# A change to a kernel

A Trainium2 kernel in raw Bass. Each change is traced through the code before it is run; then its result is given, and at the end why.

## The inputs

From the reference program:

~~~python
kernel_name = 'mk_vit_tower_d1_tok_img1024_r4_1e751f'
~~~

The reference program's inputs, by name, type and shape:

~~~text
x: float32 [2, 1, 1024, 256]
L0_tok_W1: float32 [256, 128]
L0_tok_b1: float32 [128]
L0_tok_W2: float32 [128, 1]
L0_tok_b2: float32 [1]
L0_attn_W_kv: float32 [256, 64]
L0_attn_g_kv: float32 [64]
L0_attn_W_kdec: float32 [64, 256]
L0_attn_W_vdec: float32 [64, 256]
L0_attn_W_q: float32 [256, 128]
L0_attn_W_qdec: float32 [128, 256]
L0_attn_W_krope: float32 [256, 512]
L0_attn_W_qrope: float32 [128, 512]
L0_attn_W_o: float32 [256, 256]
L0_ffn_gate_weight: float32 [8, 256]
L0_ffn_gate_up_proj: float32 [8, 512, 256]
L0_ffn_down_proj: float32 [8, 256, 256]
L0_ffn_similarity_matrix: float32 [8, 8]
~~~

## The kernel

This version passes the check below. Parts that the changes do not touch are left out, as marked.

~~~python
from contextlib import ExitStack
import concourse.bass as bass
from concourse import mybir
F32 = mybir.dt.float32
F32R = mybir.dt.float32r
BF16 = mybir.dt.bfloat16
ALU = mybir.AluOpType
ACT = mybir.ActivationFunctionType
AX = mybir.AxisListType
P = 128
B, T, D = 2, 1024, 256
TT = B * T // P
BT = T // P
DC = D // P
HEADS, CON, ROPE = 16, 16, 32
HD = CON + ROPE
J = 4
G = HEADS // J
# ... lines 19 to 24 stand in the diff
NW = B * T // W
BIG = float(2 ** 100)
LOWEST = -3.0e38
class Chain:
    def __init__(self, eng, sem, base=0):
        self.eng, self.sem, self.base, self.n = eng, sem, base, 0
    def did(self, ins):
        self.n += 1
        ins.then_inc(self.sem, 1)
        return ins
    def settle(self):
        self.eng.wait_ge(self.sem, self.base + self.n)
def head_start(eng, *sems):
    for s in sems:
        eng.sem_inc(s, 1)
def three(pe, out, stat, mov, first=True, last=True):
    (sh, sl), (mh, ml) = stat, mov
    pe.matmul(out, sh, mh, start=first, stop=False)
# ... lines 43 to 45 left out
PREPARE = [(stage, int(n)) for stage, n in (event.split(":") for event in """
    sums:0 sums:1 norm:0 sums:2 norm:1 turn:0 sums:3 norm:2 turn:1 norm:3 rank:0 turn:2
    rank:1 rms:0 turn:3 rank:2 rms:1 stack:0 rank:3 rms:2 stack:1 rms:3 stack:2 stack:3""".split())]
def prepare(nc, d, k):
    with ExitStack() as ctx:
        def sb(name, shape, dt=F32):
            return ctx.enter_context(nc.sbuf_tensor(name, shape, dt))
        def sem(name):
            return ctx.enter_context(nc.semaphore(name))
        xT = sb("xT", [P, DC, B * T])
# ... lines 56 to 60 left out
        hid = sb("hid", [P, 2, W])
# ... lines 62 to 87 left out
        xT_in, x_in = ([sem(f"{name}{n}") for n in range(NW)] for name in ("xT_in", "x_in"))
        tok_w_in, low_w_in, dec_w_in, tab_in = (sem(n) for n in (
            "tok_w_in", "low_w_in", "dec_w_in", "tab_in"))
        hid_ps, hid_ready, en_ps = sem("hid_ps"), sem("hid_ready"), sem("en_ps")
        diff_ready, exp_ready, var_ready, sd_ready = (sem(n) for n in ("diff_ready", "exp_ready", "var_ready", "sd_ready"))
        xn_ready, turned, xn_turned = (sem(n) for n in ("xn_ready", "turned", "xn_turned"))
        const_ready, kv_ps, kv_sq, kv_mean, kv_sd = (sem(n) for n in (
            "const_ready", "kv_ps", "kv_sq", "kv_mean", "kv_sd"))
        qc_ps, qc_ready = sem("qc_ps"), sem("qc_ready")
        kvn_ready, kv_turned, kv_hi, kv_split = sem("kvn_ready"), sem("kv_turned"), sem("kv_hi"), sem("kv_split")
        dve_step, pool_step = sem("dve_step"), sem("pool_step")
        wt_ready, h_weighted, kvn_read = sem("wt_ready"), sem("h_weighted"), sem("kvn_read")
        with nc.Block() as block:
            @block.sync
            def _(sp):
                sp.dma_start(w1[:], d["W1"].rearrange("(c p) h -> p c h", p=P)).then_inc(tok_w_in, 16)
                for n in range(NW):
                    sp.dma_start(xT[:, :, n * W:(n + 1) * W],
                                 d["xT"].rearrange("(c p) n -> p c n", p=P)[:, :, n * W:(n + 1) * W]).then_inc(xT_in[n], 16)
                    if n == 0:
                        sp.dma_start(b1[:], d["b1"].rearrange("(p a) -> p a", a=1)).then_inc(tok_w_in, 16)
                        sp.dma_start(w2[:], d["W2"]).then_inc(tok_w_in, 16)
                        sp.dma_start(b2[:], d["b2"].rearrange("(p a) -> p a", a=1).to_broadcast([P, 1])).then_inc(tok_w_in, 16)
# ... lines 111 to 115 left out
                sp.dma_start(gkv[:], d["g_kv"].rearrange("(a r) -> a r", a=1).to_broadcast([P, KVR])).then_inc(low_w_in, 16)
                sp.dma_start(wkr[:], d["W_krope"].rearrange("(c p) n -> p c n", p=P)).then_inc(dec_w_in, 16)
                sp.dma_start(wqx[:, :, 0:J * ROPE], d["W_qrope"].rearrange("p (g n) -> p g n", g=G)).then_inc(dec_w_in, 16)
                sp.dma_start(wqx[:, :, J * ROPE:J * HD], d["W_qdec"].rearrange("p (g n) -> p g n", g=G)).then_inc(dec_w_in, 16)
                for r in range(2):
                    rows = slice(r * KVR, (r + 1) * KVR)
                    sp.dma_start(wkx[rows, :, 0:J * CON], d["W_kdec"].rearrange("p (g n) -> p g n", g=G)).then_inc(dec_w_in, 16)
                    sp.dma_start(wkx[rows, :, J * CON:], d["W_vdec"].rearrange("p (g n) -> p g n", g=G)).then_inc(dec_w_in, 16)
                sp.dma_start(k["cos"][:], d["cos"].rearrange("(t p) r -> p t r", p=P)).then_inc(tab_in, 16)
                sp.dma_start(k["sin"][:], d["sin"].rearrange("(t p) r -> p t r", p=P)).then_inc(tab_in, 16)
                sp.wait_ge(tab_in, 32)
            @block.gpsimd
            def _(pool):
# ... lines 129 to 145 left out
                for n in range(POOL_WEIGHTS, NW):
                    tiles = slice(4 * n, 4 * n + 4)
                    pool.wait_ge(x_in[n], 16)
                    pool.wait_ge(wt_ready, 1)
                    pool.tensor_tensor(k["h"][:, tiles, :], xin[:, tiles, :],
                                       wt[:, tiles].rearrange("p (t a) -> p t a", a=1).to_broadcast([P, 4, D]),
                                       ALU.mult).then_inc(h_weighted, 1)
# ... lines 153 to 163 left out
            def _(pe):
# ... lines 165 to 178 left out
                for stage, n in PREPARE:
                    if stage == "turn":
                        pe.wait_ge(xn_ready, 4 * n + 4)
                        for c in range(DC):
# ... lines 183 to 188 left out
                            last.then_inc(turned, 1)
# ... lines 190 to 215 left out
            def _(act):
# ... lines 217 to 224 left out
                for stage, n in PREPARE:
                    tiles = slice(4 * n, 4 * n + 4)
                    if stage == "norm":
                        act.wait_ge(var_ready, n + 1)
                        act.activation(sd[:, tiles], ve[:, tiles], ACT.Sqrt).then_inc(sd_ready, 1)
                    elif stage == "turn":
                        for c in range(DC):
                            m = n * DC + c
                            act.wait_ge(turned, m + 1)
                            act.activation(k["xn"][:, c, n * W:(n + 1) * W], ps[4 + m % 2][:], ACT.Copy).then_inc(xn_turned, 1)
                    elif stage == "rank":
# ... lines 236 to 239 left out
                        act.activation(k["qc"][:, n * W:(n + 1) * W], ps[n % 2][:], ACT.Copy).then_inc(qc_ready, 1)
                    elif stage == "rms":
                        act.wait_ge(kv_mean, n + 1)
                        act.activation(kvs[:, tiles], kvm[:, tiles], ACT.Sqrt).then_inc(kv_sd, 1)
                    elif stage == "stack":
# ... lines 245 to 247 left out
                        act.activation(kvhi[:, n % 2, :], ps[6 + n % 2][:], ACT.Copy).then_inc(kv_hi, 1)
            @block.vector
            def _(dve):
# ... lines 251 to 257 left out
                dve.tensor_tensor(de[:], en[:], en[:], ALU.subtract).then_inc(diff_ready, 1)
# ... lines 259 to 261 left out
                dve.tensor_tensor(wt[:], ex[:], rs[:], ALU.mult).then_inc(wt_ready, 1)
# ... lines 263 to 265 left out
                for stage, n in PREPARE:
                    tiles = slice(4 * n, 4 * n + 4)
                    if stage == "sums":
# ... lines 269 to 281 left out
                        dve.tensor_scalar(ve[:, tiles], mv[:, tiles, 1], 1e-5, None, ALU.add).then_inc(var_ready, 1)
                    elif stage == "norm":
                        dve.wait_ge(sd_ready, n + 1)
                        step.did(dve.reciprocal(rstd[:, tiles], sd[:, tiles]))
                        step.settle()
                        for t in range(4 * n, 4 * n + 4):
                            dve.tensor_scalar(xn[:, t, :], k["h"][:, t, :], mv[:, t, 0:1], rstd[:, t:t + 1],
                                              ALU.subtract, ALU.mult).then_inc(xn_ready, 1)
                    elif stage == "rank":
                        dve.wait_ge(kv_sq, n + 1)
                        step.did(dve.tensor_reduce(kvr[:, tiles], kvsq[:, tiles, :], AX.X, ALU.add))
                        step.settle()
                        dve.tensor_scalar(kvm[:, tiles], kvr[:, tiles], 1.0 / KVR, 1e-6, ALU.mult, ALU.add).then_inc(kv_mean, 1)
                    elif stage == "rms":
                        dve.wait_ge(kv_sd, n + 1)
                        step.did(dve.reciprocal(kvr[:, tiles], kvs[:, tiles]))
                        step.settle()
                        dve.tensor_tensor(
                            kvn[:, tiles, :], ps[2 + n % 2][:, 0:4 * KVR].rearrange("p (t r) -> p t r", r=KVR),
                            kvr[:, tiles].rearrange("p (t a) -> p t a", a=1).to_broadcast([P, 4, KVR]), ALU.mult).then_inc(kvn_read, 1)
                        dve.wait_ge(kvn_read, n + 1)
                        for r in range(2):
                            last = dve.tensor_tensor(kvd[:, tiles, r * KVR:(r + 1) * KVR], kvn[:, tiles, :],
                                                     gkv[:].rearrange("p (a r) -> p a r", a=1).to_broadcast([P, 4, KVR]), ALU.mult)
                        last.then_inc(kvn_ready, 1)
                    elif stage == "stack":
                        dve.wait_ge(kv_hi, n + 1)
                        dve.scalar_tensor_tensor(out=k["kv"][:, n * W:(n + 1) * W], in0=kvhi[:, n % 2, :].bitcast(F32),
                                                 scalar=lowrow[:, 0:1], in1=ps[6 + n % 2][:],
                                                 op0=ALU.mult, op1=ALU.add).then_inc(kv_split, 1)
def chunks():
    for t in range(BT):
        for ck in range(t // 4 + 1):
            yield t, ck, min(W, (t + 1) * P - ck * W)
def steps():
    for c in range(BT // 4):
        for kt in range(4 * c + 4):
            yield c, kt, max(0, kt - 4 * c) * P
CH = list(chunks())
ST = list(steps())
NC, NS = len(CH), len(ST)
# ... lines 323 to 329 stand in the diff
def slot(tiles):
    first, after = tiles
    order = """T0 S2 S3 V0 S4 S5 X0 X1 T1 S6 X2 X3 S7 P0 X4 X5 S8 X6 P1 X7 V1 S9 X8 X9
               P2 S10 X10 X11 V2 S11 M0 V3 N0 N1 O0"""
    for event in order.split():
        what, i = event[0], int(event[1:])
        if what != "P":
            yield what, i
        elif first + i < after:
            yield what, first + i
def slots(g, last):
    for b in range(B):
        half = g * 2 + b
        final = last and b == B - 1
        for j in range(J):
            more = not (final and j == J - 1)
            tiles = (0, 0) if final else TILES[j]
            ev = [e for e in slot(tiles) if more or e[0] not in "NTXM"]
            yield half * J + j, half, j, b, ev
def attention(nc, k):
    with ExitStack() as ctx:
        def sb(name, shape, dt=F32):
            return ctx.enter_context(nc.sbuf_tensor(name, shape, dt))
        def sem(name):
            return ctx.enter_context(nc.semaphore(name))
# ... lines 355 to 369 stand in the diff
        xn, qc, kv, vst, att = (k[n] for n in ("xn", "qc", "kv", "vst", "att"))
        ident, ident_b, mask_qk, mask_kq = (k[n] for n in ("ident", "ident_b", "mask_qk", "mask_kq"))
        prep = [ctx.enter_context(nc.psum_tensor(f"prep{i}", [P, W], F32)) for i in range(2)]
        mxp = [ctx.enter_context(nc.psum_tensor(f"mxp{i}", [P, W], F32)) for i in range(2)]
# ... lines 374 to 425 stand in the diff
                        pe.matmul(out[:, 0:J * ROPE], xn[:, c, tok], k["wkr"][:, c, cols], start=(c == 0), stop=(c == DC - 1))
# ... lines 427 to 447 stand in the diff
                    else:
                        pe.wait_ge(max_taken, 1 + hd * NC + (x - 1))
                    out = mxp[x % 2]
# ... lines 451 to 468 stand in the diff
                    if kt == 0:
                        pe.wait_ge((mrow_ready, mrow2_ready)[c], 1 + hd + 1)
                    if not (isinstance(hd, int) and hd * NS + u < 2):
                        pe.wait_ge(exp_done, 1 + hd * NS + (u - 1))
                    left = min(lo, W - FULL)
                    q = slice(c * W + left, (c + 1) * W)
                    key = slice(kt * P, (kt + 1) * P)
# ... lines 476 to 482 stand in the diff
                def values(hd, j, b, v):
                    if v == 0:
                        pe.wait_ge(o_taken, 1 + hd)
                    for u in range(*VALUES[v]):
                        c, kt, lo = ST[u]
                        pe.wait_ge(exp_done, 1 + hd * NS + (u + 1))
                        for i in range(lo // P, 4):
                            last = pe.matmul(acc[32 * i:32 * i + 32, c * P:(c + 1) * P], vst[:, b, kt, j, :],
                                             prob[:, u, i * P:(i + 1) * P], start=(kt == 0), stop=(kt == 4 * c + i))
                    last.then_inc(av_done, 1)
                def turn_output(hd):
                    pe.wait_ge(o_taken, 1 + hd + 1)
                    pe.wait_ge(att_ready, 1 + hd)
                    for c in range(2):
                        last = pe.transpose(otr[:, c * P:(c + 1) * P], osb[:, c * P:(c + 1) * P], ident[:])
                    last.then_inc(o_turned, 1)
                def group(g, last):
# ... lines 500 to 507 stand in the diff
                            elif what == "V":
                                values(hd, j, b, i)
                            elif what == "N":
                                score(hd + 1, nj % 2, i)
# ... lines 512 to 538 stand in the diff
                    group(g, False)
                group(G - 1, True)
            @block.scalar
            def _(act):
# ... lines 543 to 569 stand in the diff
                    if u < 2 and not (isinstance(hd, int) and hd == 0):
                        act.wait_ge(av_done, 1 + hd * NV - NV + 1)
                    elif u >= 2:
                        act.wait_ge(av_done, 1 + hd * NV)
                    act.activation(prob[:, u, lo:W], sc[u % 2][:, lo:W], ACT.Exp, scale=SCALE).then_inc(exp_done, 1)
                def group(g, last):
                    for hd, half, j, b, events in slots(g, last):
                        for what, i in events:
                            if what == "S":
                                exponential(hd, i)
                            elif what == "N":
                                exponential(hd + 1, i)
                            elif what == "T":
                                operands(hd + 1, (j + 1) % 2, i)
                            elif what == "M":
# ... lines 585 to 593 stand in the diff
                for u in range(2):
                    exponential(0, u)
                with act.Fori(0, G - 1) as g:
                    group(g, False)
# ... lines 598 to 634 stand in the diff
                    dve.tensor_copy(osb[:], acc[:, 0:2 * P]).then_inc(o_taken, 1)
                def divide(hd, g, j, b):
                    dve.wait_ge(o_turned, 1 + hd + 1)
                    o = otr[:, 0:BT * 32].rearrange("p (t r) -> p t r", t=BT)
                    dve.wait_ge(att_ready, 1 + hd)
                    dve.reciprocal(rcp[:], o[:, :, CON]).then_inc(o_step, 1)
                    dve.wait_ge(o_step, hd + 1)
                    dst = att[:, b * BT:(b + 1) * BT, bass.ds((g * J + j) * CON, CON)]
                    dve.tensor_tensor(dst, o[:, :, 0:CON],
                                      rcp[:].rearrange("p (t a) -> p t a", a=1).to_broadcast([P, BT, CON]),
                                      ALU.mult).then_inc(att_ready, 1)
                def group(g, last):
                    for hd, half, j, b, events in slots(g, last):
                        for what, i in events:
                            if what == "V" and i == NV - 1:
                                take_output(hd)
# ... lines 651 to 669 stand in the diff
                group(G - 1, True)
def experts(nc, d, k):
    with ExitStack() as ctx:
        def sb(name, shape, dt=F32):
            return ctx.enter_context(nc.sbuf_tensor(name, shape, dt))
        def sem(name):
            return ctx.enter_context(nc.semaphore(name))
        att, h, ident = k["att"], k["h"], k["ident"]
        wo = sb("wo", [P, DC, D])
        attT = sb("attT", [P, DC, B * T])
        stats = sb("stats2", [P, TT, 6])
        mv = sb("mv2", [P, TT, 2])
        ve = sb("ve2", [P, TT])
# ... lines 683 to 686 left out
        yh = sb("yh", [P, DC, B * T], F32R)
        yl = sb("yl", [P, DC, B * T], F32R)
        gw = sb("gw", [P, DC, 32])
        lgs = sb("lgs", [P, W])
# ... lines 691 to 696 left out
        sg = sb("sg", [P, 2, FC, W])
        hm = sb("hm", [P, 2, FC, W])
        hmh = sb("hmh", [P, 2, FC, W], F32R)
        hml = sb("hml", [P, 2, FC, W], F32R)
        R = {n: sb("r_" + n, [P, TT, E]) for n in ("lg", "ex", "p", "eq", "cd", "f1", "f2", "p2", "wd", "cb")}
        S = {n: sb("s_" + n, [P, TT]) for n in ("mx", "sum", "r", "m1", "m2", "c", "w1", "w2", "t")}
# ... lines 703 to 708 left out
        ps = [ctx.enter_context(nc.psum_tensor(f"pc{i}", [P, W], F32)) for i in range(8)]
        def quarter(i, r=0):
            return ps[4 + 2 * r + i // 2][:, (i % 2) * D:(i % 2 + 1) * D]
        (wo_in, gw_in, at_turned, at_ready, o_ps, h_ready, var_ready, sd_ready, xn_ready, y_turned, y_full, y_hi, y_lo,
         lg_ps, lg_max, ex_ready, pres_ready, pres_ps, cb_ready, w_split, gu_ps, sg_ready, hm_ready,
         hmh_ready, hml_ready, w_hi, dn_ps, acc_done, dve_step, pool_step, out_done, const2, gw_zero, gw_ready, lg_raw, lg_taken, prim_ready) = (sem(n) for n in (
# ... lines 715 to 719 left out
        ex_in = [sem(f"ex_in{u}") for u in range(2)]
        with nc.Block() as block:
            @block.sync
            def _(sp):
# ... lines 724 to 726 left out
                sp.dma_start(M["sim"][:].rearrange("p a b -> p (a b)"),
                             d["sim"].rearrange("a b -> (a b)").rearrange("(o n) -> o n", o=1).to_broadcast([P, E * E])).then_inc(gw_in, 16)
# ... lines 729 to 738 left out
            def _(pool):
                pool.memset(gw[:], 0.0).then_inc(gw_zero, 1)
                pool.iota(iot[:], pattern=[[-1, E]], base=E, channel_multiplier=0,
                          allow_small_or_imprecise_dtypes=True).then_inc(pool_step, 1)
                pool.memset(M["id"][:], 0.0).then_inc(pool_step, 1)
                pool.wait_ge(pool_step, 2)
# ... lines 745 to 748 left out
                def low_weights(e, u):
                    pool.wait_ge(w_hi, e + 1)
                    pool.tensor_tensor(gul[:, u], gu[:, u], guh[:, u].bitcast(F32), ALU.subtract)
                    pool.tensor_tensor(dnl[:, u], dn[:, u], dnh[:, u].bitcast(F32), ALU.subtract).then_inc(w_split, 1)
                low_weights(0, 0)
                for n in range(NW):
                    for c in range(DC):
                        cols = slice(n * W, (n + 1) * W)
                        pool.wait_ge(y_hi, n * DC + (c + 1))
                        pool.tensor_tensor(yl[:, c, cols], yT[:, c, cols], yh[:, c, cols].bitcast(F32), ALU.subtract).then_inc(y_lo, 1)
# ... lines 759 to 763 left out
            def _(pe):
# ... lines 765 to 781 left out
                def turn(n):
                    pe.wait_ge(xn_ready, 4 * n + 4)
                    for c in range(DC):
                        m = n * DC + c
                        if m >= 2:
                            pe.wait_ge(y_hi, m - 1)
                        for i in range(4):
                            last = pe.transpose(ps[6 + m % 2][:, i * P:(i + 1) * P], xn[:, 4 * n + i, c * P:(c + 1) * P], ident[:])
                        last.then_inc(y_turned, 1)
# ... lines 791 to 807 left out
                def up(e, u, n):
                    it = e * NW + n
                    cols = slice(n * W, (n + 1) * W)
# ... lines 811 to 862 left out
            def _(act):
                def high_weights(e2, u, first):
# ... lines 865 to 869 left out
                    act.activation(dnh[:, u], dn[:, u], ACT.Copy).then_inc(w_hi, 1)
                for n in range(NW):
                    for c in range(DC):
                        m = n * DC + c
                        act.wait_ge(at_turned, m + 1)
                        act.activation(attT[:, c, n * W:(n + 1) * W], ps[m % 4][:], ACT.Copy).then_inc(at_ready, 1)
# ... lines 876 to 878 left out
                def high_tokens(n):
                    act.wait_ge(o_ps, 4 * n + 4)
                    for c in range(DC):
                        m = n * DC + c
                        cols = slice(n * W, (n + 1) * W)
                        act.wait_ge(y_turned, m + 1)
                        act.activation(yT[:, c, cols], ps[6 + m % 2][:], ACT.Copy)
                        act.activation(yh[:, c, cols], ps[6 + m % 2][:], ACT.Copy).then_inc(y_hi, 1)
# ... lines 887 to 890 left out
                def high_hidden(it, r):
                    for fc in range(FC):
                        act.wait_ge(hm_ready, 1 + it * FC + (fc + 1))
                        act.activation(hmh[:, r, fc, :], hm[:, r, fc, :], ACT.Copy).then_inc(hmh_ready, 1)
                def pair(e2, first, more):
                    for u in range(2):
                        for n in range(NW):
# ... lines 898 to 903 left out
                            if first and u == 0 and n == 0:
                                act.wait_ge(lg_raw, 1)
                                act.activation(lgs[:], ps[6][:], ACT.Copy).then_inc(lg_taken, 1)
# ... lines 907 to 924 left out
            def _(dve):
# ... lines 926 to 929 left out
                def add_attention(n):
                    for t in range(4 * n, 4 * n + 4):
                        dve.wait_ge(o_ps, t + 2 - t % 2)
                        dve.tensor_tensor(h[:, t, :], h[:, t, :], quarter(t % 4), ALU.add).then_inc(h_ready, 1)
                head_start(dve, hm_ready, acc_done)
                add_attention(0)
                for n in range(NW):
                    tiles = range(4 * n, 4 * n + 4)
# ... lines 938 to 944 left out
                    dve.tensor_scalar(ve[:, 4 * n:4 * n + 4], mv[:, 4 * n:4 * n + 4, 1], 1e-5, None, ALU.add).then_inc(var_ready, 1)
# ... lines 946 to 951 left out
                    for t in tiles:
                        dve.tensor_scalar(xn[:, t, :], h[:, t, :], mv[:, t, 0:1], rstd[:, t:t + 1],
                                          ALU.subtract, ALU.mult).then_inc(xn_ready, 1)
                def gated(it, r):
                    for fc in range(FC):
                        dve.wait_ge(sg_ready, it * FC + (fc + 1))
                        dve.tensor_tensor(hm[:, r, fc, :], sg[:, r, fc, :], ps[2 * fc + 1][:], ALU.mult).then_inc(hm_ready, 1)
                    for fc in range(FC):
                        dve.wait_ge(hmh_ready, it * FC + (fc + 1))
                        dve.tensor_tensor(hml[:, r, fc, :], hm[:, r, fc, :], hmh[:, r, fc, :].bitcast(F32), ALU.subtract).then_inc(hml_ready, 1)
# ... lines 962 to 979 left out
                did(dve.tensor_reduce(S["mx"][:], R["p2"][:], AX.X, ALU.max))
                dve.tensor_tensor(R["lg"][:], R["p2"][:], wide("mx"), ALU.subtract).then_inc(lg_max, 1)
                dve.wait_ge(ex_ready, 1)
                did(dve.tensor_reduce(S["sum"][:], R["ex"][:], AX.X, ALU.add))
# ... lines 984 to 994 left out
                dve.tensor_reduce(V["pres"][:], R["f1"][:].rearrange("p t e -> p e t"), AX.X, ALU.add).then_inc(pres_ready, 1)
# ... lines 996 to 1020 left out
                did(dve.tensor_tensor(M["cd"][:], M["eq"][:], over_i(iot), ALU.mult))
# ... lines 1022 to 1025 left out
                did(dve.tensor_scalar(V["stay"][:], V["go"][:], -1.0, 1.0, ALU.mult, ALU.add))
                did(dve.tensor_tensor(M["map"][:], M["map"][:], over_j(V["go"]), ALU.mult))
                did(dve.tensor_tensor(M["t"][:], M["id"][:], over_j(V["stay"]), ALU.mult))
                did(dve.tensor_tensor(M["map"][:], M["map"][:], M["t"][:], ALU.add))
                for j in range(E):
                    step.did(dve.tensor_tensor(prod[:, :, j, :], R["wd"][:], M["map"][:, :, j].rearrange("p (a e) -> p a e", a=1).to_broadcast([P, TT, E]), ALU.mult))
                step.settle()
                dve.tensor_reduce(R["cb"][:], prod[:], AX.X, ALU.add).then_inc(cb_ready, 1)
                dve.wait_ge(cb_ready, 1)
                def pair(e2, first):
                    for u in range(2):
                        for n in range(NW):
                            it = e2 * (2 * NW) + (u * NW + n)
                            if first and u == 0 and n < 3:
# ... lines 1040 to 1051 left out
def tower(nc, d):
    with ExitStack() as ctx:
        def sb(name, shape, dt=F32):
            return ctx.enter_context(nc.sbuf_tensor(name, shape, dt))
        k = {
            "h": sb("h", [P, TT, D]),
            "cos": sb("cos", [P, BT, ROPE]), "sin": sb("sin", [P, BT, ROPE]),
            "ident": sb("ident", [P, P]), "ident_b": sb("ident_b", [P, P], BF16),
            "mask_qk": sb("mask_qk", [P, P], BF16), "mask_kq": sb("mask_kq", [P, P], BF16),
            "pmax": sb("pmax", [P, 2, BT]),
        }
        with ExitStack() as inner:
            def sbi(name, shape, dt=F32):
                return inner.enter_context(nc.sbuf_tensor(name, shape, dt))
            att = sb("att", [P, TT, D])
            k.update({
                "xn": sbi("xnT", [P, DC, B * T]), "qc": sbi("qc", [P, B * T]), "kv": sbi("kv", [P, B * T], F32R),
# ... lines 1069 to 1081 stand in the diff
            'L0_attn_W_vdec', 'L0_attn_W_q', 'L0_attn_W_qdec', 'L0_attn_W_krope', 'L0_attn_W_qrope', 'L0_attn_W_o']
def kernel(**inputs):
    import numpy as np
    import concourse.bacc as bacc
    from concourse.bass_utils import run_bass_kernel_spmd
    nc = bacc.Bacc("TRN2", target_bir_lowering=False, num_devices=1, dynamic_dma_scratch_size=1024)
    nc.disable_value_cache = True
    x = np.asarray(inputs["x"])
    tokens = x.reshape(B * T, D)
    arrays = {n.split("_", 2)[2]: np.ascontiguousarray(inputs[n]) for n in _WEIGHTS}
    arrays["x"] = np.ascontiguousarray(tokens)
    arrays["xT"] = np.ascontiguousarray(tokens.T)
    arrays["gateT"] = np.ascontiguousarray(np.asarray(inputs["L0_ffn_gate_weight"]).T)
# ... lines 1095 to 1097 left out
    inv_freq = 1.0 / 10000.0 ** (np.arange(0, ROPE, 2, dtype=np.float32) / ROPE)
    freqs = np.outer(np.arange(T, dtype=np.float32), inv_freq)
    arrays["cos"] = np.cos(np.concatenate([freqs, freqs], -1)).astype(np.float32)
    arrays["sin"] = np.sin(np.concatenate([-freqs, freqs], -1)).astype(np.float32)
    d = {n: nc.dram_tensor("in_" + n, a.shape, mybir.dt.from_np(a.dtype), kind="ExternalInput").ap()
         for n, a in arrays.items()}
    d["out"] = nc.dram_tensor("out_h", (B * T, D), F32, kind="ExternalOutput").ap()
    tower(nc, d)
    r = run_bass_kernel_spmd(nc, [{"in_" + n: a for n, a in arrays.items()}], core_ids=[0])
    return r.results[0]["out_h"].reshape(B, T, D)
~~~

## The check

Each version is built for the chip and then run in the instruction-level simulator with its race detector on. The run must end, and the outputs must be finite and agree with the reference within bounds. A version can fail by a data race, a semaphore race, a deadlock, NaN or inf, wrong values, a read of memory that it has not written, or a refusal by the build. The simulator fills memory that was never written with NaN and refuses most reads of bytes that still belong to an earlier tile. The race detector takes semaphore waits and drains, with what follows from them, as order. Queue order serves between TensorE's matmuls and transposes, except in the row-tile case below; on another engine it does not order a compute instruction's write after an earlier compute instruction's read, whatever the distance. It also counts as data races, when nothing orders them, two engines on one PSUM bank and 32-partition quadrant, reads included; two matmuls from different row tiles of one tiling mode into one bank and quadrant; and two Pool instructions in which different Q7 cores both read or both write the same 16 partitions, the cores being counted from each operand's start partition. A wait on an engine's compute instruction covers its earlier compute instructions. Most reads of SBUF or PSUM bytes last written under another tensor's name are refused, padding included.

## Change 1, to the kernel above

~~~diff
--- before.py
+++ after.py
@@ -19,6 +19,8 @@
 KVR, QR = 64, 128
 E, F = 8, 256
 FC = F // P
+LOW = 64
+ROWS = LOW + HD
 TOKH = 128
 W = 512
 FULL = 256
@@ -323,7 +325,6 @@
 EARLY = [x for x in range(NC) if CH[x][0] < 4]
 LATE = [x for x in range(NC) if CH[x][0] >= 4]
 RAWS = BT
-POOL_FIRST, DVE_FIRST = (2, 5, 7), (0, 1, 3, 4, 6)
 TILES = ((0, 3), (3, 6), (6, 8), (8, 8))
 VALUES = ((0, 3), (3, 5), (5, 9), (9, 12))
 NV = len(VALUES)
@@ -355,15 +356,13 @@
         Q0, K0 = 2 * J * ROPE, 2 * J * ROPE + J * CON
         V0 = 2 * J * ROPE + 2 * J * CON
         SCALE = float(1.0 / (float(HD) ** 0.5))
-        raw = sb("raw", [P, RAWS, J * (2 * ROPE + 2 * CON)])
+        raw = sb("raw", [P, RAWS, 2 * J * ROPE])
         roc = sb("roc", [P, 2, 2 * J, ROPE])
         ros = sb("ros", [P, 2, 2 * J, ROPE])
-        kraw = sb("kraw", [P, 2, J, HD])
-        qd = sb("qd", [P, 2, BT, J, 2, HD])
-        khl = sb("khl", [P, 2, BT, J, 2, HD], F32R)
+        qk = sb("qk", [P, 2, BT, J, 2, LOW])
+        mq = sb("mq", [P, 2, BT, J, CON + 2], F32R)
         prob = sb("prob", [P, NS, W])
         mx = sb("mx", [P, 2, BT])
-        mcol = sb("mcol", [P, 2, BT, 2], F32R)
         osb = sb("osb", [P, 2 * P])
         rcp = sb("rcp", [P, BT])
         kst, qa, qb = k["kst"], k["qa"], k["qb"]
@@ -374,52 +373,41 @@
         sc = [ctx.enter_context(nc.psum_tensor(f"sc{i}", [P, W], F32)) for i in range(2)]
         acc = ctx.enter_context(nc.psum_tensor("acc", [P, W], F32))
         otr = ctx.enter_context(nc.psum_tensor("otr", [P, W], F32))
-        (proj_done, raw_ready, arr_ready, k_turned, q_turned, kst_ready, qa_ready, qb_ready, max_ps, max_taken,
+        (proj_done, raw_ready, arr_ready, qk_turned, khi_ready, klo_ready, qa_ready, qb_ready, max_ps, max_taken,
          mcol_ready, m_turned, mrow_ready, mrow2_ready, score_ps, exp_done, av_done, o_taken, o_turned, att_ready,
-         pool_step, dve_step, o_step, arr_step, first_arr, first_dve_arr) = (sem(n) for n in (
-             "proj_done", "raw_ready", "arr_ready", "k_turned", "q_turned", "kst_ready", "qa_ready", "qb_ready",
+         pool_step, dve_step, o_step, arr_step, first_arr, pads_ready) = (sem(n) for n in (
+             "proj_done", "raw_ready", "arr_ready", "qk_turned", "khi_ready", "klo_ready", "qa_ready", "qb_ready",
              "max_ps", "max_taken", "mcol_ready", "m_turned", "mrow_ready", "mrow2_ready", "score_ps", "exp_done", "av_done",
-             "o_taken", "o_turned", "att_ready", "at_pool_step", "at_dve_step", "o_step", "arr_step", "first_arr", "first_dve_arr"))
+             "o_taken", "o_turned", "att_ready", "at_pool_step", "at_dve_step", "o_step", "arr_step", "first_arr", "pads_ready"))
         def next_half(g, b):
             return (g, 1) if b == 0 else (g + 1, 0)
-        def arrange(eng, step, before, n, b, tiles, done):
-            first = isinstance(n, int) and n == 0
-            if not first:
-                eng.wait_ge(k_turned, 1 + n * (2 * J) - 2 * J)
-                eng.wait_ge(q_turned, 1 + n * (2 * J) - 2 * J)
-            for i, t in enumerate(tiles):
-                u, w = (int(eng is nc.gpsimd) if first else t % 2), t % RAWS
-                if first and i:
-                    eng.wait_ge(done, i)
+        def bank(n, t):
+            return prep[t % 2 if isinstance(n, int) and n == 0 else 0]
+        def arrange(eng, step, before, n, b, done):
+            for t in range(BT):
+                u, w = t % 2, t % RAWS
                 eng.wait_ge(raw_ready, n * BT + (t + 1))
-                rope = raw[:, w, 0:2 * J * ROPE].rearrange("p (h r) -> p h r", r=ROPE)
+                rope = raw[:, w, :].rearrange("p (h r) -> p h r", r=ROPE)
                 cos = k["cos"][:, t:t + 1, :].to_broadcast([P, 2 * J, ROPE])
                 eng.tensor_tensor(roc[:, u], rope, cos, ALU.mult)
                 for lo, hi in ((0, ROPE // 2), (ROPE // 2, 0)):
                     sin = k["sin"][:, t:t + 1, lo:lo + ROPE // 2].to_broadcast([P, 2 * J, ROPE // 2])
-                    eng.tensor_tensor(ros[:, u, :, lo:lo + ROPE // 2], rope[:, :, hi:hi + ROPE // 2], sin, ALU.mult)
-                keys = raw[:, w, K0:V0].rearrange("p (h r) -> p h r", r=CON)
-                eng.tensor_copy(kraw[:, u, :, 0:CON], keys)
-                eng.tensor_copy(khl[:, b, t, :, 0, 0:CON], keys).then_inc(step, 1)
-                eng.wait_ge(step, before * 2 + (2 * i + 1))
-                for r in range(2):
-                    eng.tensor_tensor(qd[:, b, t, :, r, CON:HD], roc[:, u, J:2 * J], ros[:, u, J:2 * J], ALU.add)
-                eng.tensor_tensor(kraw[:, u, :, CON:HD], roc[:, u, 0:J], ros[:, u, 0:J], ALU.add)
-                eng.tensor_tensor(khl[:, b, t, :, 0, CON:HD], roc[:, u, 0:J], ros[:, u, 0:J],
-                                  ALU.add).then_inc(step, 1)
-                eng.wait_ge(step, before * 2 + (2 * i + 2))
-                eng.tensor_tensor(khl[:, b, t, :, 1, :], kraw[:, u], khl[:, b, t, :, 0, :].bitcast(F32),
-                                  ALU.subtract).then_inc(done, 1)
+                    last = eng.tensor_tensor(ros[:, u, :, lo:lo + ROPE // 2], rope[:, :, hi:hi + ROPE // 2], sin, ALU.mult)
+                last.then_inc(step, 1)
+                eng.wait_ge(step, before + (t + 1))
+                eng.tensor_tensor(qk[:, b, t, :, 1, 0:ROPE], roc[:, u, 0:J], ros[:, u, 0:J], ALU.add)
+                eng.tensor_tensor(qk[:, b, t, :, 0, 0:ROPE], roc[:, u, J:2 * J], ros[:, u, J:2 * J],
+                                  ALU.add).then_inc(done, 1)
         with nc.Block() as block:
             @block.tensor
             def _(pe):
-                def project(g, b, n, t, turned):
-                    if t >= 2:
-                        pe.wait_ge(raw_ready, n * BT + (t - 1))
-                    if turned is not None:
-                        pe.wait_ge(kst_ready, 1 + turned)
-                        pe.wait_ge(qb_ready, 1 + turned)
-                    out = prep[t % 2]
+                def project(g, b, n, t):
+                    if isinstance(n, int) and n == 0:
+                        if t >= 2:
+                            pe.wait_ge(raw_ready, t - 1)
+                    else:
+                        pe.wait_ge(raw_ready, n * BT + t)
+                    out = bank(n, t)
                     tok = slice((b * BT + t) * P, (b * BT + t + 1) * P)
                     cols = bass.ds(g * J * ROPE, J * ROPE)
                     for c in range(DC):
@@ -427,21 +415,15 @@
                     pe.matmul(out[:, J * ROPE:J * (ROPE + HD)], qc[:, tok], k["wqx"][:, bass.ds(g, 1), :], start=True, stop=True)
                     pe.matmul(out[:, J * (ROPE + HD):7 * J * CON], kv[:, tok].bitcast(F32), k["wkx"][:, bass.ds(g, 1), :],
                               start=True, stop=True).then_inc(proj_done, 1)
-                def turn(hd, j, b, hh, projected):
-                    pe.wait_ge(raw_ready, projected)
-                    pe.wait_ge(kst_ready, 1 + hd * 2 + hh)
-                    for i in range(4):
-                        last = pe.transpose(prep[0][0:2 * HD, i * P:(i + 1) * P],
-                                            khl[:, b, 4 * hh + i, j].rearrange("p a r -> p (a r)").bitcast(F32), ident[:])
-                    last.then_inc(k_turned, 1)
+                def turn(hd, j, b, hh):
                     pe.wait_ge(qb_ready, 1 + hd * 2 + hh)
                     for i in range(4):
-                        last = pe.transpose(prep[1][0:2 * HD, i * P:(i + 1) * P],
-                                            qd[:, b, 4 * hh + i, j].rearrange("p a r -> p (a r)"), ident[:])
-                    last.then_inc(q_turned, 1)
+                        last = pe.transpose(prep[1][0:ROWS, i * P:(i + 1) * P],
+                                            qk[:, b, 4 * hh + i, j].rearrange("p s x -> p (s x)")[:, 0:ROWS], ident[:])
+                    last.then_inc(qk_turned, 1)
                 def maximum(hd, r, x):
                     t, ck, w = CH[x]
-                    pe.wait_ge(kst_ready, 1 + hd * 2 + (1 + t // 4))
+                    pe.wait_ge(klo_ready, 1 + hd * 2 + (1 + t // 4))
                     pe.wait_ge(qb_ready, 1 + hd * 2 + (1 + t // 4))
                     if x < 2:
                         pe.wait_ge((mrow_ready, mrow2_ready)[x], 1 + hd)
@@ -451,18 +433,18 @@
                     q = slice(t * P, (t + 1) * P)
                     diagonal = ck == t // 4
                     full = max(w, FULL)
-                    keys = kst[0:2 * HD, r, ck * W:ck * W + full]
-                    pe.matmul(out[:, 0:full], qa[0:2 * HD, r, q], keys, start=True, stop=False)
-                    last = pe.matmul(out[:, 0:full], qb[0:2 * HD, r, q], keys, start=False, stop=not diagonal)
+                    keys = kst[0:ROWS, r, ck * W:ck * W + full]
+                    pe.matmul(out[:, 0:full], qa[0:ROWS, r, q], keys, start=True, stop=False)
+                    last = pe.matmul(out[:, 0:full], qb[:, r, q], keys, start=False, stop=not diagonal)
                     if diagonal:
                         last = pe.matmul(out[:, w - P:w], ident_b[:], mask_qk[:], start=False, stop=True)
                     last.then_inc(max_ps, 1)
-                def turn_maxima(hd, r):
+                def turn_maxima(hd, b, j):
                     pe.wait_ge(mcol_ready, hd + 1)
                     for hh in range(2):
                         for i in range(4):
-                            last = pe.transpose(mxp[hh][0:2, i * P:(i + 1) * P],
-                                                mcol[:, r, 4 * hh + i, :].bitcast(F32), ident[:])
+                            last = pe.transpose(mxp[hh][0:CON + 2, i * P:(i + 1) * P],
+                                                mq[:, b, 4 * hh + i, j, :].bitcast(F32), ident[:])
                         last.then_inc(m_turned, 1)
                 def score(hd, r, u):
                     c, kt, lo = ST[u]
@@ -476,7 +458,7 @@
                     out = sc[u % 2]
                     diagonal = kt >= 4 * c
                     pe.matmul(out[:, left:W], kst[:, r, key], qa[:, r, q], start=True, stop=False)
-                    last = pe.matmul(out[:, left:W], kst[0:2 * HD, r, key], qb[0:2 * HD, r, q], start=False, stop=not diagonal)
+                    last = pe.matmul(out[:, left:W], kst[0:ROWS, r, key], qb[:, r, q], start=False, stop=not diagonal)
                     if diagonal:
                         last = pe.matmul(out[:, lo:lo + P], ident_b[:], mask_kq[:], start=False, stop=True)
                     last.then_inc(score_ps, 1)
@@ -500,8 +482,6 @@
                     for hd, half, j, b, events in slots(g, last):
                         ng, nb = next_half(g, b)
                         nj, tb = (j + 1, b) if j < J - 1 else (0, nb)
-                        projected = half * BT + BT + (0 if last and b == B - 1 else TILES[j][0])
-                        turned = hd * 2 + 2
                         for what, i in events:
                             if what == "S":
                                 score(hd, j % 2, i)
@@ -512,27 +492,27 @@
                             elif what == "T":
                                 if j == J - 1 and i == 0:
                                     pe.wait_ge(arr_ready, 1 + half * BT + BT)
-                                turn(hd + 1, nj, tb, i, projected)
-                                turned = turned + 1
+                                turn(hd + 1, nj, tb, i)
                             elif what == "X":
                                 maximum(hd + 1, nj % 2, i)
                             elif what == "M":
-                                turn_maxima(hd + 1, nj % 2)
+                                turn_maxima(hd + 1, tb, nj)
                             elif what == "P":
-                                project(ng, nb, half + 1, i, turned)
-                                projected = projected + 1
+                                project(ng, nb, half + 1, i)
                             else:
                                 turn_output(hd)
-                head_start(pe, k_turned, q_turned, av_done, o_turned)
+                head_start(pe, qk_turned, av_done, o_turned)
                 for t in range(BT):
-                    project(0, 0, 0, t, None)
+                    project(0, 0, 0, t)
                 for hh in range(2):
-                    for tiles, arranged in ((POOL_FIRST, first_arr), (DVE_FIRST, first_dve_arr)):
-                        pe.wait_ge(arranged, sum(t < 4 * hh + 4 for t in tiles))
-                    turn(0, 0, 0, hh, BT)
+                    pe.wait_ge(first_arr, 4 * hh + 4)
+                    if hh == 0:
+                        pe.wait_ge(pads_ready, 4)
+                        pe.wait_ge(raw_ready, BT)
+                    turn(0, 0, 0, hh)
                     for x in EARLY if hh == 0 else LATE:
                         maximum(0, 0, x)
-                turn_maxima(0, 0)
+                turn_maxima(0, 0, 0)
                 for u in range(2):
                     score(0, 0, u)
                 with pe.Fori(0, G - 1) as g:
@@ -543,27 +523,26 @@
                 def take_raw(n, b, t):
                     act.wait_ge(proj_done, n * BT + (t + 1))
                     if not (isinstance(n, int) and n == 0):
-                        act.wait_ge(k_turned, 1 + n * (2 * J) - 2 * J + 2)
-                        act.wait_ge(q_turned, 1 + n * (2 * J) - 2 * J)
+                        act.wait_ge(qk_turned, 1 + n * (2 * J) - 2 * J + 2)
                         act.wait_ge(av_done, 1 + n * (NV * J) - NV * J)
-                    src = prep[t % 2]
-                    act.activation(raw[:, t % RAWS, :], src[:, 0:V0], ACT.Copy)
-                    act.activation(qd[:, b, t, :, :, 0:CON],
-                                   src[:, Q0:K0].rearrange("p (h a r) -> p h a r", a=1, r=CON).to_broadcast([P, J, 2, CON]),
-                                   ACT.Copy)
+                    src = bank(n, t)
+                    content = src[:, Q0:V0].rearrange("p (s h r) -> p h s r", s=2, r=CON)
+                    act.activation(raw[:, t % RAWS, :], src[:, 0:Q0], ACT.Copy)
+                    act.activation(qk[:, b, t, :, :, ROPE:HD], content, ACT.Copy)
+                    act.activation(mq[:, b, t, :, 0:CON], content[:, :, 0, :], ACT.Copy)
                     act.activation(vst[:, b, t, :, 0:CON], src[:, V0:V0 + J * CON].rearrange("p (h r) -> p h r", r=CON),
                                    ACT.Copy).then_inc(raw_ready, 1)
                 def operands(hd, r, hh):
                     cols = slice(hh * W, (hh + 1) * W)
-                    act.wait_ge(k_turned, 1 + hd * 2 + (hh + 1))
+                    act.wait_ge(qk_turned, 1 + hd * 2 + (hh + 1))
                     if not (isinstance(hd, int) and hd < 2):
                         act.wait_ge(av_done, 1 + hd * NV - NV)
-                    act.activation(kst[0:2 * HD, r, cols], prep[0][0:2 * HD, :], ACT.Copy).then_inc(kst_ready, 1)
-                    act.wait_ge(q_turned, 1 + hd * 2 + (hh + 1))
-                    act.activation(qa[0:2 * HD, r, cols], prep[1][0:2 * HD, :], ACT.Copy).then_inc(qa_ready, 1)
+                    act.activation(kst[LOW:ROWS, r, cols], prep[1][LOW:ROWS, :], ACT.Copy).then_inc(khi_ready, 1)
+                    act.activation(qa[0:HD, r, cols], prep[1][0:HD, :], ACT.Copy)
+                    act.activation(qa[LOW:ROWS, r, cols], prep[1][0:HD, :], ACT.Copy).then_inc(qa_ready, 1)
                 def max_rows(hd, r):
                     act.wait_ge(m_turned, hd * 2 + 1)
-                    act.activation(qa[2 * HD:2 * HD + 2, r, 0:W], mxp[0][0:2, :], ACT.Copy).then_inc(mrow_ready, 1)
+                    act.activation(qa[ROWS - CON:ROWS + 2, r, 0:W], mxp[0][0:CON + 2, :], ACT.Copy).then_inc(mrow_ready, 1)
                 def exponential(hd, u):
                     lo = ST[u][2]
                     act.wait_ge(score_ps, hd * NS + (u + 1))
@@ -585,9 +564,10 @@
                                 max_rows(hd + 1, (j + 1) % 2)
                             elif what == "P":
                                 take_raw(half + 1, 1 - b, i)
-                head_start(act, kst_ready, exp_done, mrow_ready)
+                head_start(act, exp_done, mrow_ready)
                 for t in range(BT):
                     take_raw(0, 0, t)
+                act.wait_ge(pads_ready, 4)
                 for hh in range(2):
                     operands(0, 0, hh)
                 max_rows(0, 0)
@@ -598,37 +578,41 @@
                 group(G - 1, True)
             @block.gpsimd
             def _(pool):
+                for i, pad in enumerate((kst[HD - CON:LOW], qa[HD - CON:LOW], qb[0:LOW])):
+                    pool.memset(pad.bitcast(F32), 0.0).then_inc(pads_ready, 1)
+                    pool.wait_ge(pads_ready, i + 1)
+                pool.memset(qk[:].rearrange("p b t j s x -> p (b t j) (s x)")[:, :, HD:LOW], 0.0).then_inc(pads_ready, 1)
                 head_start(pool, arr_ready)
-                arrange(pool, pool_step, 0, 0, 0, POOL_FIRST, first_arr)
-                pool.wait_ge(first_arr, len(POOL_FIRST))
-                pool.wait_ge(first_dve_arr, len(DVE_FIRST))
-                n0 = len(POOL_FIRST)
+                pool.wait_ge(first_arr, BT)
                 with pool.Fori(0, G - 1) as g:
-                    arrange(pool, pool_step, n0 + g * 2 * BT, g * 2 + 1, 1, range(BT), arr_ready)
-                    arrange(pool, pool_step, n0 + g * 2 * BT + BT, g * 2 + 2, 0, range(BT), arr_ready)
-                arrange(pool, pool_step, n0 + (2 * G - 2) * BT, 2 * G - 1, 1, range(BT), arr_ready)
+                    arrange(pool, pool_step, g * (2 * BT), g * 2 + 1, 1, arr_ready)
+                    arrange(pool, pool_step, g * (2 * BT) + BT, g * 2 + 2, 0, arr_ready)
+                arrange(pool, pool_step, (2 * G - 2) * BT, 2 * G - 1, 1, arr_ready)
             @block.vector
             def _(dve):
-                def low_queries(hd, r, hh):
+                def low_parts(hd, r, hh):
                     cols = slice(hh * W, (hh + 1) * W)
+                    dve.wait_ge(khi_ready, hd * 2 + (hh + 1))
+                    dve.tensor_tensor(kst[0:HD, r, cols], prep[1][LOW:ROWS, :],
+                                      kst[LOW:ROWS, r, cols].bitcast(F32), ALU.subtract).then_inc(klo_ready, 1)
                     dve.wait_ge(qa_ready, hd * 2 + (hh + 1))
-                    dve.tensor_tensor(qb[0:2 * HD, r, cols], prep[1][0:2 * HD, :],
-                                      qa[0:2 * HD, r, cols].bitcast(F32), ALU.subtract).then_inc(qb_ready, 1)
+                    dve.tensor_tensor(qb[LOW:ROWS, r, cols], prep[1][0:HD, :],
+                                      qa[0:HD, r, cols].bitcast(F32), ALU.subtract).then_inc(qb_ready, 1)
                 def maximum(hd, x):
                     t, ck, w = CH[x]
                     dve.wait_ge(max_ps, hd * NC + (x + 1))
                     dve.tensor_reduce(k["pmax"][:, ck, t:t + 1], mxp[x % 2][:, 0:w], AX.X, ALU.max).then_inc(max_taken, 1)
-                def maxima(hd, r):
+                def maxima(hd, r, b, j):
                     dve.wait_ge(max_taken, 1 + hd * NC + NC)
                     dve.tensor_tensor(mx[:, r], k["pmax"][:, 0, :], k["pmax"][:, 1, :], ALU.max).then_inc(dve_step, 1)
                     dve.wait_ge(dve_step, hd * 2 + 1)
-                    dve.tensor_scalar(mcol[:, r, :, 0], mx[:, r], -1.0, None, ALU.mult).then_inc(dve_step, 1)
+                    dve.tensor_scalar(mq[:, b, :, j, CON], mx[:, r], -1.0, None, ALU.mult).then_inc(dve_step, 1)
                     dve.wait_ge(dve_step, hd * 2 + 2)
-                    dve.scalar_tensor_tensor(out=mcol[:, r, :, 1], in0=mx[:, r], scalar=-1.0,
-                                             in1=mcol[:, r, :, 0].bitcast(F32), op0=ALU.mult, op1=ALU.subtract).then_inc(mcol_ready, 1)
+                    dve.scalar_tensor_tensor(out=mq[:, b, :, j, CON + 1], in0=mx[:, r], scalar=-1.0,
+                                             in1=mq[:, b, :, j, CON].bitcast(F32), op0=ALU.mult, op1=ALU.subtract).then_inc(mcol_ready, 1)
                 def max_rows(hd, r):
                     dve.wait_ge(m_turned, hd * 2 + 2)
-                    dve.tensor_copy(qa[2 * HD:2 * HD + 2, r, W:2 * W], mxp[1][0:2, :]).then_inc(mrow2_ready, 1)
+                    dve.tensor_copy(qa[ROWS - CON:ROWS + 2, r, W:2 * W], mxp[1][0:CON + 2, :]).then_inc(mrow2_ready, 1)
                 def take_output(hd):
                     dve.wait_ge(av_done, 1 + hd * NV + NV)
                     dve.wait_ge(o_turned, 1 + hd)
@@ -651,19 +635,19 @@
                             elif what == "O":
                                 divide(hd, g, j, b)
                             elif what == "T":
-                                low_queries(hd + 1, (j + 1) % 2, i)
+                                low_parts(hd + 1, (j + 1) % 2, i)
                             elif what == "X":
                                 maximum(hd + 1, i)
                             elif what == "M":
-                                maxima(hd + 1, (j + 1) % 2)
+                                maxima(hd + 1, (j + 1) % 2, b if j < J - 1 else 1 - b, (j + 1) % J)
                                 max_rows(hd + 1, (j + 1) % 2)
-                head_start(dve, qb_ready, max_taken, mrow2_ready, o_taken, att_ready)
-                arrange(dve, arr_step, 0, 0, 0, DVE_FIRST, first_dve_arr)
+                head_start(dve, klo_ready, qb_ready, max_taken, mrow2_ready, o_taken, att_ready)
+                arrange(dve, arr_step, 0, 0, 0, first_arr)
                 for hh in range(2):
-                    low_queries(0, 0, hh)
+                    low_parts(0, 0, hh)
                     for x in EARLY if hh == 0 else LATE:
                         maximum(0, x)
-                maxima(0, 0)
+                maxima(0, 0, 0, 0)
                 max_rows(0, 0)
                 with dve.Fori(0, G - 1) as g:
                     group(g, False)
@@ -1069,13 +1053,13 @@
                 "wkr": sbi("wkr", [P, DC, HEADS * ROPE]), "wqx": sbi("wqx", [P, G, J * HD]),
                 "wkx": sbi("wkx", [P, G, 2 * J * CON]),
                 "vst": sbi("vst", [P, 2, BT, J, 32]),
-                "kst": sbi("kst", [2 * HD + 2, 2, T], F32R),
+                "kst": sbi("kst", [ROWS + 2, 2, T], F32R),
                 "att": att,
             })
-            k["ones_rows"] = k["kst"][2 * HD:2 * HD + 2, :, :]
+            k["ones_rows"] = k["kst"][ROWS - CON:ROWS + 2, :, :]
             prepare(nc, d, k)
-            k["qa"] = sbi("qa", [2 * HD + 2, 2, T], F32R)
-            k["qb"] = sbi("qb", [2 * HD, 2, T], F32R)
+            k["qa"] = sbi("qa", [ROWS + 2, 2, T], F32R)
+            k["qb"] = sbi("qb", [ROWS, 2, T], F32R)
             attention(nc, k)
         experts(nc, d, k)
 _WEIGHTS = ['L0_tok_W1', 'L0_tok_b1', 'L0_tok_W2', 'L0_tok_b2', 'L0_attn_W_kv', 'L0_attn_g_kv', 'L0_attn_W_kdec',
~~~

### Trace

1. Hunks in order.
- Constants: `LOW = 64`, `ROWS = LOW + HD` = 112; `POOL_FIRST, DVE_FIRST` removed.
- Buffers: `raw` shrinks to 256 floats per tile; `kraw`, `qd`, `khl`, `mcol` go; `qk` and `mq` come.
- Semaphores: `qk_turned`, `khi_ready`, `klo_ready`, `pads_ready` replace the k/q turned pair, `kst_ready`, `first_dve_arr`.
- `arrange`: one step per tile, turned waits gone; `bank` puts projections after the first half on `prep[0]`.
- PE: one transpose of 112 rows into `prep[1]`; maxima transpose 18 columns of `mq`; K of 112 and 114.
- ACT: `take_raw`, `operands`, `max_rows` write `qk`, `mq`, `kst[64:112]`, `qa[0:48]`, `qa[64:112]`, `qa[96:114]`.
- Pool: four pad memsets, no first half. DVE: whole first half, `low_parts`, `maxima` into `mq`.
- Allocation: `kst`, `qa` of 114 rows, `qb` of 112, `ones_rows` = `kst[96:114]`.

2. Space per partition. `qk` is 2·8·4·2·64·4 = 32768 bytes, `mq` 4608. Removed: `qd` and `khl` 24576 each, `kraw` 1536, `mcol` 128, and `raw` falls by 4096. The total shrinks.

3. Layout. `content` is `src[:, 256:384]` split (s h r), so s=0 is query content and s=1 key content. It lands at columns 32:48 of each `qk` half. `roc[:, u, 0:J]` (key rope) goes to s=1, `J:2J` (query rope) to s=0. After the transpose, rows 0:48 of `prep[1]` are q, 48:64 the zero pad, 64:112 k. Then `kst` holds klo, zeros, khi, ones at 112:114; `qa` holds qhi, zeros, qhi, maxima; `qb` holds zeros and qlo at 64:112. The two products give klo·qhi + khi·qhi − max and khi·qlo. The arithmetic is the split intended.

4. Does `max_rows` spoil `qa[96:112]`? Rows 96:112 are q content dims 32:48, and `mq[..., 0:CON]` is the same content rounded to F32R by ACT, then transposed. `qa[64:112]` rounds the transposed fp32 content. Rounding already rounded values changes nothing, so the rewrite stores equal values. Column 16 and 17 land on rows 112 and 113, against the ones.

5. The rewrite now overlaps rows that `maximum` reads. Does anything order them? Both writers wait on `m_turned`; PE issued all `maximum` matmuls of that head earlier, and a wait on PE covers its earlier ones. The ACT operand writes precede through `qa_ready`, `qb_ready`, the maxima and `m_turned`. The next overwrite of that slot follows `av_done`, hence scores that waited on `mrow_ready` and `mrow2_ready`. Ordered.

6. Pads and never-written bytes. `kst[32:64]`, `qa[32:64]`, `qb[0:64]`, and `qk` columns 48:64 are zeroed by Pool. ACT has `act.wait_ge(pads_ready, 4)` before `operands`; DVE's klo write of rows 0:48 waits `khi_ready` behind it; PE waits 4 before its first turn. So pads never land over data. All rows 0:112 of `qa`, `qb`, `kst` are written under their own names. PE reads only columns 0:112 of each `qk` pair, so s=1 columns 48:64 stay unread.

7. Pool cores. A memset from partition 32 uses cores 0 and 1 on 32:64, while one from partition 0 uses cores 2 and 3 there. `pool.wait_ge(pads_ready, i + 1)` separates each, including the third from the `qk` memset. Starts 32, 0, 64 and 96 with counts 32, 64, 48 and 18 stay within their quadrant spans. How the left-out line fills `ones_rows` is unseen; it now has 18 rows, of which 96:112 are overwritten by khi.

8. Bank `prep[1]`. Could DVE and ACT meet there? After `khi_ready`, DVE reads rows 64:112 (quadrants 2, 3) while ACT reads 0:48 (quadrants 0, 1). The Trainium skill's PSUM page says different quadrants of a bank may be accessed at once. DVE's second read of 0:48 waits `qa_ready`, placed on the later ACT copy. The next turn waits `qb_ready`, which covers the klo read too. No meeting.

9. Bank `prep[0]`. For n≥1, project t waits `raw_ready` ≥ 8n+t, meaning tile t−1 is taken; t=0 of n=1 waits 8. The count sits on the fourth copy of `take_raw`. In the first half banks alternate, with `t - 1` waited from t=2, and the first turn waits `raw_ready` 8. The removed `projected` and `turned` waits guarded a sharing that no longer exists.

10. `arrange` lost its turned waits. Is `qk[b]` rewritten while PE transposes half n−2? ACT `take_raw` waits `qk_turned` ≥ 1+8(n−1)+2 and `av_done` ≥ 1+16(n−1); Pool waits `raw_ready` of the same tile, so the order carries. n=1 needs 3: head start plus two prologue turns. The +2 also means head 0 of half n−1 was turned, which PE did after `arr_ready` (or `first_arr`) for all eight tiles, so `raw` may be overwritten. `mq[b]` readers of half n−2 precede those `av_done` values in PE order.

11. `roc`/`ros` reuse at t+2: the wait on `step` at t+1 covers the adds of t, which precede it on that engine. Across halves, tile 7's wait covers 6, the next tile 0's covers 7. Pool starts only at `first_arr` 8, after DVE's adds. Counts: the loop reaches 16g+8+8, three trips give 48 = (2G−2)·BT; the last half reaches 56.

12. Deadlock? Prologue: PE projects, ACT takes eight tiles, DVE arranges eight, PE turns (`qb_ready` 1 from the head start), ACT `operands` waits 2, DVE `low_parts`, PE `maximum` waits `klo_ready` 2 and `qb_ready` 2. Second pass has 3 throughout. In a slot, P1 on PE needs ACT's P0 take, behind S7 only, which PE issued. T0 at j=3 needs the next half's `arr_ready` 1+8·half+8, with P0..P7 in slots j=0..2. Final group: half 7 has no P and its last head no T. No cycle.

13. Maxima indices: PE uses `tb, nj`; DVE uses `b if j < J - 1 else 1 - b, (j + 1) % J`. These agree at j=3 and elsewhere. `mq[:, b, :, j, CON]` is [128, 8], as is `mx[:, r]`; `dve_step` waits remain around the dependent pair. `mcol_ready` precedes the transpose, and content is ordered by `raw_ready`.

14. Operand rules: each low subtraction has one PSUM and one SBUF input, so no pair of SBUF inputs in different quadrants arises. DVE writing at 0 from 64, or 64 from 0, starts at quadrant boundaries; partition-shifted writes were present before in `qa[96:98]` from row 0.

15. Weighing: no fault found. The riskiest new access is the `max_rows` write over `qa[96:112]`, which matmuls read; `act.wait_ge(m_turned, hd * 2 + 1)` and its DVE twin close it. The unseen `ones_rows` fill is the remaining doubt. The forecast is a pass.

Verdict before the run: it passes the check (chance of passing: 85 in 100).

### Result

The version passed the check.

## Why change 1 passed

A near version failed with a data race:

~~~text
RaceCondition: Serialization hazard (Pool instruction with Q7 core 0 writing SBUF partitions 32-47 then Pool instruction with Q7 core 2 writing SBUF partitions 32-47): the earlier instruction is Pool instruction #22 and engine Pool is only synchronized with Pool instructions through #20 when the current instruction issues; two Q7 cores both reading, or both writing, the same 16 SBUF partitions at the same time can corrupt data and hang the Pool engine (seen on trn2 hardware). Make the Pool engine wait for the earlier instruction's completion before it issues the current one.
Earlier instruction:
[cut]
~~~

From that version to this one:

~~~diff
--- before.py
+++ after.py
@@ -508,5 +508,5 @@
                     pe.wait_ge(first_arr, 4 * hh + 4)
                     if hh == 0:
-                        pe.wait_ge(pads_ready, 2)
+                        pe.wait_ge(pads_ready, 4)
                         pe.wait_ge(raw_ready, BT)
                     turn(0, 0, 0, hh)
@@ -568,5 +568,5 @@
                 for t in range(BT):
                     take_raw(0, 0, t)
-                act.wait_ge(pads_ready, 2)
+                act.wait_ge(pads_ready, 4)
                 for hh in range(2):
                     operands(0, 0, hh)
@@ -579,7 +579,7 @@
             @block.gpsimd
             def _(pool):
-                for pad in (kst[HD - CON:LOW], qa[HD - CON:LOW], qb[0:LOW]):
-                    last = pool.memset(pad.bitcast(F32), 0.0)
-                last.then_inc(pads_ready, 1)
+                for i, pad in enumerate((kst[HD - CON:LOW], qa[HD - CON:LOW], qb[0:LOW])):
+                    pool.memset(pad.bitcast(F32), 0.0).then_inc(pads_ready, 1)
+                    pool.wait_ge(pads_ready, i + 1)
                 pool.memset(qk[:].rearrange("p b t j s x -> p (b t j) (s x)")[:, :, HD:LOW], 0.0).then_inc(pads_ready, 1)
                 head_start(pool, arr_ready)
~~~

The change could most easily have broken in the pad memsets that Pool gains. `kst[HD - CON:LOW]` and `qa[HD - CON:LOW]` start at partition 32, so with cores counted from the operand's start, core 0 writes 32-47. `qb[0:64]` starts at 0, so core 2 writes 32-47 there. The tensors differ, but the hazard concerns the 16 partitions.

The near version issued the three memsets in a row and incremented only on the last. Its message names core 0 and then core 2 writing 32-47, with earlier instruction #22 and Pool synchronized only through #20. The pair is likely the `qa` memset followed by the `qb` memset; the cut message does not show it. Here each memset carries `.then_inc(pads_ready, 1)` and is followed by `pool.wait_ge(pads_ready, i + 1)`, so each completes before the next. The third wait also separates `qb` from the `qk` memset, whose operand starts at partition 0.

The deciding rule is the one in the message and the check. The Trainium skill's GPSIMD page supports the need for a wait: consecutive Pool instructions are not a barrier between the cores.

The other risk, `max_rows` rewriting `qa[96:112]`, is closed by the `m_turned` waits and by storing the same rounded content.

On a chip. No chip run of this version is shown, and a pass in the simulator leaves that open.

The trace in hindsight. The forecast was right. Step 7 decided it: it counted cores 0 and 1 on 32:64 for a start of 32, cores 2 and 3 for a start of 0, and quoted the wait that separates the memsets. That is the near version's fault. The closing step ranked the `qa[96:112]` rewrite as riskier, but step 7 had closed the real one.

Step 12 is false in "behind S7 only": ACT's queue also holds T0, T1 and S2 to S6 before P0. PE issues what they need before P1, so the conclusion stands. Its "Second pass has 3 throughout" is false too: the second prologue turn waits for `qb_ready` 2, and DVE for `khi_ready` and `qa_ready` 2; the earlier first-pass increments meet the turn's wait, so there is still no deadlock.

Step 7's doubt about the `ones_rows` fill rested on left-out lines; the pass settles it for the check, as it does the `prep[1]` sharing in step 8 and the rewrite in steps 4 and 5.

To carry over. When a change adds Pool instructions on operands with different start partitions, count the Q7 cores from each start and look for a completion wait or an explicit drain between any two in which different cores both read or both write the same 16 partitions, even if the tensors differ.
